# A change to a kernel

A Trainium2 kernel in raw Bass. Each change is traced through the code before it is run; then its result is given, and at the end why.

## The inputs

From the reference program:

~~~python
kernel_name = 'mk_vit_tower_cls_d1_tok_img768_r4_ca2e52'
~~~

The reference program's inputs, by name, type and shape:

~~~text
x: float32 [16, 3, 128, 128]
cls_tok: float32 [1, 1, 192]
L0_tok_pl_w: float32 [192, 3, 16, 16]
L0_tok_pl_b: float32 [192]
L0_tok_pl_dw: float32 [192, 1, 3, 3]
L0_tok_pl_pw: float32 [192, 192, 1, 1]
L0_tok_pl_pwb: float32 [192]
L0_tok_pg_w1: float32 [192, 768, 1, 1]
L0_tok_pg_b1: float32 [192]
L0_tok_pg_dw: float32 [192, 1, 3, 3]
L0_tok_pg_pw: float32 [192, 192, 1, 1]
L0_tok_pg_pwb: float32 [192]
L0_tok_pg_w2: float32 [192, 192, 1, 1]
L0_tok_pg_b2: float32 [192]
L0_tok_alpha: float32 [1, 192, 1, 1]
L0_tok_f1_dw: float32 [192, 1, 3, 3]
L0_tok_f1_pw: float32 [192, 192, 1, 1]
L0_tok_f1_pwb: float32 [192]
L0_tok_f2_dw: float32 [192, 1, 3, 3]
L0_tok_f2_pw: float32 [192, 192, 1, 1]
L0_tok_f2_pwb: float32 [192]
L0_tok_f3_dw: float32 [192, 1, 3, 3]
L0_tok_f3_pw: float32 [192, 192, 1, 1]
L0_tok_f3_pwb: float32 [192]
L0_tok_ln_g: float32 [192]
L0_tok_ln_b: float32 [192]
L0_tok_cls: float32 [1, 1, 192]
L0_attn_gamma: float32 [192]
L0_attn_beta: float32 [192]
L0_attn_w_qkv: float32 [2304, 192]
L0_attn_w_out: float32 [192, 768]
L0_attn_b_out: float32 [192]
L0_attn_sparsity: float32 []
L0_ffn_router_w: float32 [8, 192]
L0_ffn_Wg: float32 [8, 768, 192]
L0_ffn_Wu: float32 [8, 768, 192]
L0_ffn_Wd: float32 [8, 192, 768]
~~~

## The kernel

This version passes the check below. Parts that the changes do not touch are left out, as marked.

~~~python
from contextlib import ExitStack
import concourse.bass as bass
from concourse import mybir
F32 = mybir.dt.float32
F32R = mybir.dt.float32r
BF16 = mybir.dt.bfloat16
I32 = mybir.dt.int32
U32 = mybir.dt.uint32
ALU = mybir.AluOpType
ACT = mybir.ActivationFunctionType
AX = mybir.AxisListType
B, C, IMG, PATCH = 16, 3, 128, 16
G = IMG // PATCH
S = G * G
D = 192
HD = D // 2
NP_ = B * S
NT = NP_ + 2 * B
BH = B // 2
HALF = NP_ // 2
KC = C * PATCH * PATCH // 128
HEADS, DH = 12, 64
INNER = HEADS * DH
KEYS = S + 2
TT = 9
E, HID = 8, 4 * D
HC = HID // 128
EPS = 1e-5
PASSES = 5
ROWS = [128] * 8 + [NT - NP_]
ACT_TILES = (7, 5)
EARLY = 6
DVE_ROWS = 6
FREE0, FREE1 = 16512, 229344
PL_B, PL_PWB, PG_B1, PG_PWB, PG_B2, ALPHA, F1_PWB, F2_PWB = range(8)
# ... lines 36 to 47 stand in the diff
            for k in shape[1:]:
                n *= k
            n *= 2 if dt == BF16 else 4
            at = (plan[zone] + 31) // 32 * 32
            plan[zone] = at + n
            assert plan[zone] <= FREE1, (name, plan[zone])
            return nc.alloc_sbuf_tensor_at(name, list(shape), dt, offset=at)
        def sem(name):
            return ctx.enter_context(nc.semaphore(name))
        def due(v):
            return not (isinstance(v, int) and v <= 0)
        plan["kept"] = FREE0
        ident = place("kept", "ident", [128, 128], F32)
        ones = place("kept", "ones", [128, 128], F32)
# ... lines 62 to 74 left out
        wsum = place("kept", "wsum", [128, 2, 96], F32)
        wabs = place("kept", "wabs", [128, 2], F32)
        wscale = place("kept", "wscale", [128, 8], F32)
        qrank = place("kept", "qrank", [128, 7], F32)
        thr = place("kept", "thr", [128, TT], I32)
# ... lines 80 to 96 left out
        top8 = place("kept", "top8", [128, TT, 8], F32)
        idx8 = place("kept", "idx8", [128, TT, 8], U32)
        idxf = place("kept", "idxf", [128, TT, 2], F32)
# ... lines 100 to 106 stand in the diff
        patch = place("tok", "patch", [128, KC, NP_], F32)
        plw_sb = place("tok", "plw_sb", [128, KC, D], F32)
        wf_sb = place("tok", "wf_sb", [128, KC, D], F32)
        w1_sb = place("tok", "w1_sb", [128, 2, C * D], F32)
        haar_sb = place("tok", "haar_sb", [128, 2, 256], F32)
        padA = place("tok", "padA", [HD, 2, 2, G + 2, G + 2, BH], F32)
        padB = place("tok", "padB", [HD, 2, 2, G + 2, G + 2, BH], F32)
        dwA = place("tok", "dwA", [HD, 2, NP_], F32)
        dwB = place("tok", "dwB", [HD, 2, NP_], F32)
        loc = place("tok", "loc", [HD, 2, NP_], F32)
        g2 = place("tok", "g2", [HD, 2, NP_], F32)
# ... lines 118 to 141 stand in the diff
        OH = place("out", "OH", [128, HC, NT], F32R)
        OL = place("out", "OL", [128, HC, NT], F32R)
        assert plan["out"] <= plan["att"] - TT * INNER * 4
        O_AT = plan["att"] - TT * INNER * 4
        plan["moe"] = W0
# ... lines 147 to 166 left out
        PS = ctx.enter_context(nc.psum_tensor("PS", [128, 8, 512], F32))
        l_fold, l_plw, l_vecs, l_dws, l_pws = (sem(n) for n in ("l_fold", "l_plw", "l_vecs", "l_dws", "l_pws"))
        l_patch = [[sem(f"l_patch{h}{k}") for k in range(KC // 2)] for h in range(2)]
        l_wqkv, l_wout, l_ident, l_rows, l_cls, l_small = (
            sem(n) for n in ("l_wqkv", "l_wout", "l_ident", "l_rows", "l_cls", "l_small"))
        l_o = [sem(f"l_o{t}") for t in range(TT)]
        l_exp = sem("l_exp")
        pads_zero, h8_zero = sem("pads_zero"), sem("h8_zero")
        fold_done, fold_copied = sem("fold_done"), sem("fold_copied")
        tanh_done, gate_done = sem("tanh_done"), sem("gate_done")
        job_done, job_copied = sem("job_done"), sem("job_copied")
        tap_done, product_done, sum_done, mix_done = (sem(n) for n in ("tap_done", "product_done", "sum_done", "mix_done"))
        wsum_ready, wmean_ready, wmean_read = sem("wsum_ready"), sem("wmean_ready"), sem("wmean_read")
        dve_done = sem("dve_done")
        var_ready, std_ready = sem("var_ready"), sem("std_ready")
        abs_in, abs_done = sem("abs_in"), sem("abs_done")
        asum_set, far_ready, far_summed, below_done = (sem(n) for n in ("asum_set", "far_ready", "far_summed", "below_done"))
        lev_ready, signs_done = [sem("lev_ready0"), sem("lev_ready1")], [sem("signs_done0"), sem("signs_done1")]
# ... lines 185 to 195 stand in the diff
        x6_ready, xfT_done, xfh_done, xfl_done = (sem(n) for n in ("x6_ready", "xfT_done", "xfh_done", "xfl_done"))
        logits_done, diff_ready, exp2_done = sem("logits_done"), sem("diff_ready"), sem("exp2_done")
        router_split, lgT_done, lgT_copied, logits_read = (
            sem(n) for n in ("router_split", "lgT_done", "lgT_copied", "logits_read"))
        half_added = sem("half_added")
        w_hi, w_lo = sem("w_hi"), sem("w_lo")
        gu_done, silu_done, hp_done, hh_done, hl_done = (
            sem(n) for n in ("gu_done", "silu_done", "hp_done", "hh_done", "hl_done"))
        down_done, down_added = sem("down_done"), sem("down_added")
        stored = sem("stored")
        block = ctx.enter_context(nc.Block())
        JOBS = [("loc", 0), ("loc", 1), ("g", 0), (PW_PL, 0), ("g", 1), (PW_PG, 0), (PW_G2, 0), (PW_PL, 1), (PW_PG, 1),
# ... lines 208 to 227 left out
        def slot(h):
            return h % 2 * (HEADS // 2) + h // 2
        def patch_rows(b):
# ... lines 231 to 236 stand in the diff
        @block.sync
        def _(sp):
            sp.dma_start(haar_sb[:], haar).then_inc(l_fold, 16)
            sp.dma_start(w1_sb[:], w1t).then_inc(l_fold, 16)
            sp.dma_start(plw_sb[:], plw).then_inc(l_plw, 16)
            for h in range(2):
                for k in range(0, KC, 2):
                    c = slice(h * HALF, (h + 1) * HALF)
                    sp.dma_start(patch[:, k:k + 2, c], patches[:, k:k + 2, c]).then_inc(l_patch[h][k // 2], 16)
            def store_o(b, r):
                sp.wait_ge(o_ready, b + 1)
# ... lines 248 to 257 stand in the diff
                    sp.dma_start(O[0:ROWS[t], t, :], o_scr[t * 128:t * 128 + ROWS[t], :]).then_inc(l_o[t], 16)
            def load_expert(e):
                if due(3 * e):
                    sp.wait_ge(w_lo, 3 * e)
                sp.dma_start(raw_a[:], wgu_d[bass.ts(e, 1), 0:128, :].rearrange("e p n -> (e p) n")).then_inc(l_exp, 16)
                for half in range(2):
                    sp.dma_start(raw_b[64 * half:64 * half + 64, :],
                                 wgu_d[bass.ts(e, 1), 128:D, :].rearrange("e p n -> (e p) n")).then_inc(l_exp, 16)
                sp.dma_start(raw_d[:], wd_d[bass.ts(e, 1)].rearrange("e p c n -> (e p) c n")).then_inc(l_exp, 16)
# ... lines 267 to 278 left out
        def _(pool):
# ... lines 280 to 287 left out
            for half in range(2):
                pool.dma_start(router[64 * half:64 * half + 64, 1, :], router_d[128:D, :]).then_inc(l_small, 16)
# ... lines 290 to 292 left out
            for n in range(10):
                for tap in range(1, 9):
                    pool.wait_ge(product_done, 18 * n + 2 * tap + 2)
                    if due(8 * n + tap - 1):
                        pool.wait_ge(sum_done, 8 * n + tap - 1)
# ... lines 298 to 318 stand in the diff
                    if due(TT * (e - 1)):
                        pool.wait_ge(down_done, TT * (e - 1))
                pool.tensor_tensor(Wl[r][:], raw_a[:], Wh[r].bitcast(F32)[:], ALU.subtract).then_inc(w_lo, 1)
                pool.wait_ge(w_lo, 3 * e + 1)
                pool.tensor_tensor(Wm[r][64:128, :], raw_b[64:128, :], Wm[r].bitcast(F32)[64:128, :],
                                   ALU.subtract).then_inc(w_lo, 1)
                pool.wait_ge(w_lo, 3 * e + 2)
                pool.tensor_tensor(Dhl[r][:, :, D:2 * D], raw_d[:], Dhl[r].bitcast(F32)[:, :, 0:D], ALU.subtract).then_inc(w_lo, 1)
            rests(0, 0)
            rests(1, 1)
            with pool.Fori(1, E // 2) as j:
                rests(2 * j, 0)
                rests(2 * j + 1, 1)
        @block.scalar
# ... lines 333 to 339 stand in the diff
            act.activation(gate[:, 0, :], vecs[:, ALPHA, :], ACT.Tanh).then_inc(tanh_done, 1)
            act.wait_ge(fold_done, 1)
            for pc in range(2):
                act.activation(wf_sb[:, pc:pc + 3:2, :],
                               PS[:, 4 + 2 * pc, 0:2 * D].rearrange("p (c d) -> p c d", c=2), ACT.Copy).then_inc(fold_copied, 1)
                act.activation(wf_sb[:, 4 + pc, :], PS[:, 5 + 2 * pc, 0:D], ACT.Copy).then_inc(fold_copied, 1)
            act.wait_ge(pads_zero, 2)
            def copy_job(j):
                kind, h = JOBS[j]
# ... lines 349 to 351 left out
                for m in range(2):
                    ps = PS[0:HD, 2 * (j % 4) + m, :]
# ... lines 354 to 372 left out
            def products_of(n, first=0, last=9):
# ... lines 374 to 379 left out
                for tap in range(first, last):
                    if n and tap:
                        act.wait_ge(sum_done, 8 * (n - 1) + tap)
                    for m in range(2):
                        dst, src, w = tap_args(n, tap, m, DVE_ROWS, G)
                        if tap:
                            dst = products[:, tap - 1, m, :].rearrange("p (y n) -> p y n", y=G - DVE_ROWS)
# ... lines 387 to 399 left out
                act.activation(rstd[:, 1, :], rstd[:, 0, :], ACT.Sqrt).then_inc(std_ready, 1)
            for n in range(3):
                sqrt(n + 1)
# ... lines 403 to 409 stand in the diff
                    act.wait_ge(lev_ready[which], p + 1)
                    for t in range(ACT_TILES[which], TT):
                        i = p * (TT - ACT_TILES[which]) + t - ACT_TILES[which]
                        if i >= 2:
                            act.wait_ge(signs_done[which], i - 1)
                        act.activation(act_junk[0:ROWS[t], i % 2, 0:n], mag[0:ROWS[t], t, :], ACT.Sign,
                                       bias=lev[0:ROWS[t], t:t + 1], scale=-1.0,
                                       accum_out=signs[0:ROWS[t], t:t + 1]).then_inc(signs_done[which], 1)
            sign_counts(0, AB, D)
            for n in range(6):
# ... lines 420 to 468 stand in the diff
                    if due(TT * (e - 1)):
                        act.wait_ge(down_done, TT * (e - 1))
                act.activation(Wh[r][:], raw_a[:], ACT.Copy).then_inc(w_hi, 1)
                act.activation(Wm[r][:], raw_b[:], ACT.Copy).then_inc(w_hi, 1)
                act.activation(Dhl[r][:, :, 0:D], raw_d[:], ACT.Copy).then_inc(w_hi, 1)
# ... lines 474 to 526 left out
        def _(pe):
            pe.wait_ge(l_fold, 32)
            for pc in range(2):
                for bank, c0, n in ((4 + 2 * pc, 0, 2 * D), (5 + 2 * pc, 2 * D, D)):
                    for k in range(2):
                        mm = pe.matmul(PS[:, bank, 0:n], haar_sb[:, k, 128 * pc:128 * pc + 128],
# ... lines 533 to 535 left out
            for j, (kind, h) in enumerate(JOBS):
# ... lines 537 to 552 left out
                if kind == PW_F3:
                    src = dw_out[DW_F3]
                    for i in range(4):
                        t = 4 * h + i
                        for k in range(2):
                            mm = pe.matmul(PS[:, b0 + i // 2, (i % 2) * D:(i % 2) * D + D],
                                           src[:, k, t * 128:t * 128 + 128], pws[:, PW_F3, k, :],
                                           start=(k == 0), stop=(k == 1))
                elif kind in ("loc", "g"):
                    w = plw_sb if kind == "loc" else wf_sb
                    for k in range(KC):
                        if kind == "loc" and k % 2 == 0:
                            pe.wait_ge(l_patch[h][k // 2], 16)
                        for m in range(2):
                            mm = pe.matmul(PS[0:HD, b0 + m, :], w[:, k, m * HD:m * HD + HD], patch[:, k, c],
                                           start=(k == 0), stop=(k == KC - 1))
                else:
                    src = g2 if kind == PW_G2 else dw_out[pw_of[kind]]
                    for m in range(2):
                        for k in range(2):
                            mm = pe.matmul(PS[0:HD, b0 + m, :], pws[:, kind, k, m * HD:m * HD + HD], src[:, k, c],
                                           start=(k == 0), stop=(k == 1))
                mm.then_inc(job_done, 1)
# ... lines 576 to 582 stand in the diff
                pe.matmul(PS[:, 0, 0:1], ones[:], far[:], start=True, stop=True).then_inc(far_summed, 1)
            sum_far(0)
            pe.wait_ge(l_ident, 16)
# ... lines 586 to 627 stand in the diff
                    pe.wait_ge(pT_copied, b)
                for h in range(HEADS):
                    tr = pe.transpose(PS[0:KEYS, 4 + h // 6, (h % 6) * KEYS:(h % 6 + 1) * KEYS], p_sb[r][:, h, :],
                                      ident[0:KEYS, 0:KEYS])
# ... lines 632 to 661 stand in the diff
                pe.wait_ge(masked2, t + 1)
                if due(t - 2):
                    pe.wait_ge(ol_done, t - 2)
                for c in range(HC):
                    tr = pe.transpose(PS[:, 2 * (t % 3) + c // 3, (c % 3) * 128:(c % 3) * 128 + ROWS[t]],
                                      O[0:ROWS[t], t, 128 * c:128 * c + 128], ident[0:ROWS[t], 0:ROWS[t]])
                tr.then_inc(oT_done, 1)
            def project(t):
# ... lines 670 to 673 left out
                for c in range(HC):
                    for x in (OH, OL):
                        mm = pe.matmul(PS[0:ROWS[t], 6 + t % 2, 0:D], x[:, c, t * 128:t * 128 + ROWS[t]], Tout[:, c, :],
# ... lines 677 to 686 left out
            for t in range(TT):
                if due(t - 3):
                    pe.wait_ge(xfl_done, t - 3)
                for c in range(2):
                    tr = pe.transpose(PS[:, t % 4, 128 * c:128 * c + ROWS[t]], X6[0:ROWS[t], t, 128 * c:128 * c + 128],
# ... lines 692 to 696 left out
            for n in range(3):
                cs = slice(352 * n, 352 * n + 352)
                ps = PS[0:E, 5 + n, 0:352]
# ... lines 700 to 704 left out
            def turn_logits():
                pe.wait_ge(lgT_copied, 3)
                for t in range(TT):
                    tr = pe.transpose(PS[0:ROWS[t], 6, E * t:E * t + E], lgT[:, t * 128:t * 128 + ROWS[t]], ident[0:E, 0:E])
                tr.then_inc(logits_done, 1)
            def gate_up(e2, k):
                r, n = k // 3, k % 3
                cs, w = moe_columns(n), BLOCKS[n][2]
# ... lines 713 to 715 left out
                for m in range(HC):
# ... lines 717 to 722 left out
                    for side in range(2):
                        c0 = side * HID + 128 * m
                        ps = PS[:, 2 * (i % 3) + side, 0:w]
# ... lines 726 to 729 left out
                        mm = pe.matmul(ps, Wm[r][0:64, c0:c0 + 128], XFl[0:64, 1, cs], start=False, stop=True)
                    mm.then_inc(gu_done, 1)
            def down(e2, k):
# ... lines 733 to 738 left out
                for i in range(3):
# ... lines 740 to 744 left out
                    cs = slice(128 * i, 128 * i + ROWS[t])
                    ps = PS[0:ROWS[t], 6 + d % 2, 0:2 * D]
                    for m in range(HC):
                        both = (ps, hH[k % 2][:, m, cs], Dhl[r][:, m, :])
                        rest = (ps[:, 0:D], hL[k % 2][:, m, cs], Dhl[r][:, m, 0:D])
                        for n_, mm_ in enumerate((both, rest) if m < HC - 1 else (rest, both)):
                            mm = pe.matmul(*mm_, start=(m == 0 and n_ == 0), stop=(m == HC - 1 and n_ == 1))
# ... lines 752 to 764 left out
        def _(dve):
            count = [0]
            def link(*steps):
                for ins in steps:
                    count[0] += 1
                    ins.then_inc(dve_done, 1)
                dve.wait_ge(dve_done, count[0])
# ... lines 772 to 781 stand in the diff
            dve.tensor_reduce(wabs[:, 1:2], wsum[:, 1, 0:24], AX.X, ALU.add).then_inc(wsum_ready, 1)
            dve.wait_ge(tanh_done, 1)
            dve.tensor_scalar(gate[:, 1, :], gate[:, 0, :], 1.0, 0.5, ALU.add, ALU.mult).then_inc(gate_done, 1)
            dve.wait_ge(gate_done, 1)
            dve.tensor_scalar(gate[:, 2, :], gate[:, 1, :], -1.0, 1.0, ALU.mult, ALU.add).then_inc(gate_done, 1)
            dve.tensor_tensor(gate[:, 3, :], gate[:, 1, :], vecs[:, PG_B2, :], ALU.mult).then_inc(gate_done, 1)
            dve.wait_ge(wmean_ready, 1)
            dve.tensor_scalar(wscale[:, 0:1], PS[:, 7, 0:1], 1.0 / (3 * INNER * D), None, ALU.mult).then_inc(wmean_read, 1)
            dve.tensor_scalar(wscale[:, 1:2], PS[:, 7, 1:2], 1.0 / (INNER * D), None, ALU.mult).then_inc(wmean_read, 1)
            dve.wait_ge(wmean_read, 2)
            link(dve.tensor_scalar(wscale[:, 2:4], wscale[:, 0:2], 1e-8, 0.5, ALU.add, ALU.mult))
            link(dve.scalar_tensor_tensor(wscale[:, 4:5], wscale[:, 0:1], wscale[:, 0:1], wscale[:, 0:1],
                                          ALU.mult, ALU.bypass))
            link(dve.tensor_scalar(wscale[:, 4:5], wscale[:, 4:5], float(DH) ** -0.5, None, ALU.mult))
# ... lines 796 to 803 stand in the diff
            link(dve.scalar_tensor_tensor(Tout[:].rearrange("p c n -> p (c n)"), flat, wscale[:, 3:4],
                                          neg1[:, 0:HC * D], ALU.is_gt, ALU.subtract))
            dve.wait_ge(l_dws, 16)
            def depthwise(n):
                for tap in range(9):
                    for m in range(2):
                        if due(18 * n + 2 * tap + m - 1):
                            dve.wait_ge(tap_done, 18 * n + 2 * tap + m - 1)
                        dst, src, w = tap_args(n, tap, m, 0, DVE_ROWS)
                        if tap == 0:
                            dve.tensor_scalar(dst, src, w, None, ALU.mult).then_inc(tap_done, 1)
# ... lines 815 to 831 left out
            def row(n, k):
                return rows[:, n, :].unsqueeze(1).to_broadcast([128, k, D])
# ... lines 834 to 863 left out
            norm(H, H, 8)
            link(dve.tensor_tensor(H[:, 0:8, :], H[:, 0:8, :], row(LN_G, 8), ALU.mult))
            link(dve.tensor_tensor(H[:, 0:8, :], H[:, 0:8, :], row(LN_B, 8), ALU.add))
# ... lines 867 to 874 stand in the diff
            dve.tensor_tensor(router_l[:], router[:, 0, :], router_h.bitcast(F32)[:, 0, :], ALU.subtract).then_inc(router_split, 1)
            dve.tensor_tensor(router_h[64:128, 1, :], router[64:128, 1, :], router_h.bitcast(F32)[64:128, 1, :],
                              ALU.subtract).then_inc(router_split, 1)
            for k, n in ((1, D), (2, INNER)):
# ... lines 879 to 905 left out
            def select(which, mag, n, k, start, slope):
# ... lines 907 to 960 left out
                link(dve.tensor_copy(far_i[0:1, :], PS[0:1, 0, 0:1]))
                left = dve.value_load(far_i[0:1, 0:1], min_val=0, max_val=NT)
                with dve.If(left > 0):
# ... lines 964 to 998 stand in the diff
                    dve.wait_ge(exp_done, b)
                dve.tensor_tensor(s_sb[:].rearrange("p (k h) n -> p k h n", k=2), sc,
                                  m.unsqueeze(3).to_broadcast([KEYS, 2, 6, KEYS]), ALU.subtract).then_inc(shifted, 1)
# ... lines 1002 to 1008 stand in the diff
                    if due(16 * b - 16 * r):
                        dve.wait_ge(o_stored[r], 16 * b - 16 * r)
                dve.tensor_tensor(o_b[r][:].rearrange("p (k h) d -> p k h d", k=2), pv[:, :, :, 0:DH],
# ... lines 1012 to 1030 stand in the diff
            select(1, OA, INNER, 2, 1.74, 0.489)
            for t in range(TT):
                p = ROWS[t]
                dve.scalar_tensor_tensor(O[0:p, t, :], OA[0:p, t, :], thr.bitcast(F32)[0:p, t:t + 1], O[0:p, t, :],
                                         ALU.is_ge, ALU.mult).then_inc(masked2, 1)
            def rest_o(t):
                dve.wait_ge(oh_done, t + 1)
                cs = slice(t * 128, t * 128 + ROWS[t])
# ... lines 1039 to 1055 left out
            for t in range(TT):
                dve.wait_ge(xfh_done, t + 1)
                cs = slice(t * 128, t * 128 + ROWS[t])
# ... lines 1059 to 1137 left out
def kernel(**inputs):
# ... lines 1139 to 1142 left out
    tok = {k[7:]: v for k, v in a.items() if k.startswith("L0_tok_")}
# ... lines 1144 to 1151 left out
    arrays = {
# ... lines 1153 to 1156 left out
        "haar": c(haar_matrix(np).astype(np.float32).reshape(2, 128, 256).transpose(1, 0, 2)),
        "ident": np.eye(128, dtype=np.float32),
        "vecs": c(vecs.reshape(8, 2, HD).transpose(2, 0, 1)),
        "dws": c(dws.reshape(2, HD, 5, 9).transpose(1, 0, 2, 3)),
# ... lines 1161 to 1167 stand in the diff
        "wgu": c(wgu),
        "wd": c(a["L0_ffn_Wd"].transpose(0, 2, 1).reshape(E, HC, 128, D).transpose(0, 2, 1, 3)),
    }
# ... lines 1171 to 1176 left out
~~~

## The check

Each version is built for the chip and then run in the instruction-level simulator with its race detector on. The run must end, and the outputs must be finite and agree with the reference within bounds. A version can fail by a data race, a semaphore race, a deadlock, NaN or inf, wrong values, a read of memory that it has not written, or a refusal by the build. The simulator fills memory that was never written with NaN and refuses most reads of bytes that still belong to an earlier tile.

## Change 1, to the kernel above

~~~diff
--- before.py
+++ after.py
@@ -36,12 +36,15 @@
 F3_PWB, LN_G, LN_B, GAMMA, BETA, B_OUT, CLS0, CLS1 = range(8)
 DW_PL, DW_PG, DW_F1, DW_F2, DW_F3 = range(5)
 PW_PL, PW_PG, PW_G2, PW_F1, PW_F2, PW_F3 = range(6)
+V_TILES = [0, 1, 2, 3, 8, 4, 5, 6, 7]
+V_FIRST = 5
 BLOCKS = [(0, 3, 384), (3, 3, 384), (6, 3, NT - 768)]
 def build_tower(nc, patches, plw, w1t, haar, ident_d, vecs_d, dws_d, pws_d, rows_d, sparsity, wqkv_d, wout_d,
                 router_d, iota_d, wgu_d, wd_d, out):
     ctx = ExitStack()
     with ctx:
         o_scr = nc.dram_tensor("o_scratch", (NT, INNER), F32, kind="Internal").ap()
+        v_scr = nc.dram_tensor("v_scratch", (NT, HEADS * (DH + 1)), F32, kind="Internal").ap()
         plan = {}
         def place(zone, name, shape, dt):
             n = 1
@@ -100,7 +103,7 @@
         topw = place("kept", "topw", [128, 4, TT], F32)
         wsel = place("kept", "wsel", [128, 2, TT, E], F32)
         wE = place("kept", "wE", [128, TT, E], F32)
-        Tqkv = place("kept", "Tqkv", [HD, 2, 3 * INNER], F32R)
+        Tqkv = place("kept", "Tqkv", [128, 2, 3 * INNER], F32R)
         Tout = place("kept", "Tout", [128, HC, D], F32R)
         W0 = plan["kept"]
         plan["tok"] = W0
@@ -118,24 +121,24 @@
         t1 = place("tok", "t1", [HD, 2, NP_], F32)
         pws = place("tok", "pws", [HD, 6, 2, D], F32)
         products = place("tok", "products", [HD, 8, 2, (G - DVE_ROWS) * G * BH], F32)
-        wq_raw = place("tok", "wq_raw", [HD, 2, 3 * INNER], F32)
+        wq_raw = place("tok", "wq_raw", [128, 2, 3 * INNER], F32)
         wo_raw = place("tok", "wo_raw", [128, HC, D], F32)
         neg1 = place("tok", "neg1", [128, 3 * INNER], F32)
         plan["att"] = W0
-        Z = place("att", "Z", [128, TT, D], F32)
+        Z = place("att", "Z", [128, TT, 256], F32)
         AB = place("att", "AB", [128, TT, D], F32)
-        XH = place("att", "XH", [HD, 2, NT], F32R)
-        XL = place("att", "XL", [HD, 2, NT], F32R)
+        XH = place("att", "XH", [128, 2, NT], F32R)
+        XL = place("att", "XL", [128, NT], F32R)
         QKT = place("att", "QKT", [128, 12, NT], F32)
         qk_b = [place("att", f"qk_b{r}", [128, 12, KEYS], F32) for r in range(2)]
-        xh_b = [place("att", f"xh_b{r}", [HD, 2, KEYS], F32R) for r in range(2)]
-        xl_b = [place("att", f"xl_b{r}", [HD, 2, KEYS], F32R) for r in range(2)]
         v_b = [place("att", f"v_b{r}", [KEYS, HEADS, DH + 1], F32) for r in range(2)]
         s_sb = place("att", "s_sb", [KEYS, HEADS, KEYS], F32)
         p_sb = [place("att", f"p_sb{r}", [KEYS, HEADS, KEYS], F32) for r in range(2)]
-        pT_sb = place("att", "pT_sb", [KEYS, HEADS, KEYS], F32)
+        pT_sb = [place("att", f"pT_sb{r}", [KEYS, HEADS, KEYS], F32) for r in range(2)]
         o_b = [place("att", f"o_b{r}", [KEYS, HEADS, DH], F32) for r in range(2)]
-        mx = place("att", "mx", [KEYS, 2, HEADS], F32)
+        mx = place("att", "mx", [KEYS, 4, HEADS], F32)
+        plan["values"] = plan["att"]
+        vt = place("values", "vt", [128, TT, HEADS, DH + 1], F32)
         O = place("att", "O", [128, TT, INNER], F32)
         plan["out"] = W0
         OA = place("out", "OA", [128, TT, INNER], F32)
@@ -185,11 +188,14 @@
         count_done = [[sem(f"count_done{w}{p}") for p in range(PASSES)] for w in range(2)]
         bit_step = [sem("bit_step0"), sem("bit_step1")]
         masked1, xT_done, xh_done, xl_done = (sem(n) for n in ("masked1", "xT_done", "xh_done", "xl_done"))
-        qk_done, qk_copied_a, qk_copied_d = sem("qk_done"), sem("qk_copied_a"), sem("qk_copied_d")
-        qkb_ready, xb_ready = sem("qkb_ready"), sem("xb_ready")
-        scores_done, v_done, pT_done, pv_done = (sem(n) for n in ("scores_done", "v_done", "pT_done", "pv_done"))
+        ones_set = sem("ones_set")
+        qkv_done, qkv_copied_a, qkv_copied_d = sem("qkv_done"), sem("qkv_copied_a"), sem("qkv_copied_d")
+        v_stored = [sem("v_stored0"), sem("v_stored1")]
+        qkb_ready = sem("qkb_ready")
+        v_loaded = [sem("v_loaded0"), sem("v_loaded1")]
+        scores_done, pT_done, pv_done = (sem(n) for n in ("scores_done", "pT_done", "pv_done"))
         max_done, shifted, exp_done = sem("max_done"), sem("shifted"), sem("exp_done")
-        pT_copied, v_copied, recip_done, o_ready = (sem(n) for n in ("pT_copied", "v_copied", "recip_done", "o_ready"))
+        pT_copied, recip_done, o_ready = (sem(n) for n in ("pT_copied", "recip_done", "o_ready"))
         o_stored = [sem("o_stored0"), sem("o_stored1")]
         masked2, oT_done, oh_done, ol_done = (sem(n) for n in ("masked2", "oT_done", "oh_done", "ol_done"))
         proj_done, proj_added = sem("proj_done"), sem("proj_added")
@@ -231,6 +237,8 @@
             return bass.DynSlice(b + (b // BH) * (HALF - BH), S, step=BH)
         def batch_cols(t, b):
             return t[:, :, patch_rows(b)], t[:, :, NP_:NT].rearrange("p c (k b) -> p c k b", k=2)[:, :, :, bass.ts(b, 1)]
+        def qkv_bank(i):
+            return (6 + i) % 8
         def moe_columns(n):
             t0, nt, w = BLOCKS[n]
             return slice(t0 * 128, t0 * 128 + w)
@@ -248,10 +256,29 @@
                 sp.dma_start(o_scr[patch_rows(b), :], o_b[r][0:S].rearrange("p h d -> p (h d)")).then_inc(o_stored[r], 16)
                 sp.dma_start(o_scr[NP_:NT, :].rearrange("(k b) n -> k b n", k=2)[:, bass.ts(b, 1), :],
                              o_b[r][S:KEYS].rearrange("p h d -> p (h d)").unsqueeze(1)).then_inc(o_stored[r], 16)
+            def load_v(b, r):
+                if due(b - 1):
+                    sp.wait_ge(pv_done, b - 1)
+                sp.dma_start(v_b[r][0:S].rearrange("p h d -> p (h d)"), v_scr[patch_rows(b), :]).then_inc(v_loaded[r], 16)
+                sp.dma_start(v_b[r][S:KEYS].rearrange("p h d -> p (h d)").unsqueeze(1),
+                             v_scr[NP_:NT, :].rearrange("(k b) n -> k b n", k=2)[:, bass.ts(b, 1), :]).then_inc(v_loaded[r], 16)
+            for i, t in enumerate(V_TILES):
+                sp.wait_ge(qkv_copied_a, i + 1)
+                sp.wait_ge(qkv_copied_d, i + 1)
+                sp.dma_start(v_scr[t * 128:t * 128 + ROWS[t], :], vt[0:ROWS[t], t].rearrange("p h d -> p (h d)"))\
+                  .then_inc(v_stored[i // V_FIRST], 16)
+            sp.wait_ge(v_stored[0], 16 * V_FIRST)
+            load_v(0, 0)
+            load_v(1, 1)
+            sp.wait_ge(v_stored[1], 16 * (TT - V_FIRST))
             for half in range(2):
-                with sp.Fori(half * (BH // 2), (half + 1) * (BH // 2)) as j:
-                    store_o(2 * j, 0)
-                    store_o(2 * j + 1, 1)
+                with sp.Fori(half * (BH // 2), (half + 1) * (BH // 2) - half) as j:
+                    for r in range(2):
+                        store_o(2 * j + r, r)
+                        load_v(2 * j + 2 + r, r)
+                if half:
+                    store_o(B - 2, 0)
+                    store_o(B - 1, 1)
                 sp.wait_ge(o_stored[0], 16 * BH * (half + 1))
                 sp.wait_ge(o_stored[1], 16 * BH * (half + 1))
                 for t in range(4 * half, 4 * half + 4 + half):
@@ -298,21 +325,6 @@
                     f, h = DWS[n]
                     dst = dw_out[f][:, :, h * HALF + DVE_ROWS * G * BH:(h + 1) * HALF]
                     pool.tensor_tensor(dst, dst, products[:, tap - 1], ALU.add).then_inc(sum_done, 1)
-            def x_copies(b, r):
-                if due(b - 1):
-                    pool.wait_ge(v_done, b - 1)
-                for src, dst in ((XH, xh_b[r]), (XL, xl_b[r])):
-                    a, c = batch_cols(src.bitcast(F32), b)
-                    pool.tensor_copy(dst[:, :, 0:S], a)
-                    last = pool.tensor_copy(dst[:, :, S:KEYS].unsqueeze(3), c)
-                last.then_inc(xb_ready, 1)
-            pool.wait_ge(xh_done, 6)
-            pool.wait_ge(xl_done, 6)
-            x_copies(0, 0)
-            x_copies(1, 1)
-            with pool.Fori(1, B // 2) as j:
-                x_copies(2 * j, 0)
-                x_copies(2 * j + 1, 1)
             def rests(e, r):
                 pool.wait_ge(w_hi, 3 * (e + 1))
                 if not (isinstance(e, int) and e < 2):
@@ -333,7 +345,9 @@
         def _(act):
             act.dma_start(vecs[:], vecs_d).then_inc(l_vecs, 16)
             act.dma_start(dws[:], dws_d).then_inc(l_dws, 16)
-            act.dma_start(wq_raw[:], wqkv_d).then_inc(l_wqkv, 16)
+            act.dma_start(wq_raw[:, 0, :], wqkv_d[0:128, :]).then_inc(l_wqkv, 16)
+            for half in range(2):
+                act.dma_start(wq_raw[64 * half:64 * half + 64, 1, :], wqkv_d[128:D, :]).then_inc(l_wqkv, 16)
             act.dma_start(wo_raw[:], wout_d).then_inc(l_wout, 16)
             act.dma_start(pws[:], pws_d).then_inc(l_pws, 16)
             act.wait_ge(l_vecs, 16)
@@ -403,7 +417,7 @@
             act.wait_ge(abs_in, 1)
             act.wait_ge(asum_set, 1)
             for t in range(TT):
-                act.activation(AB[0:ROWS[t], t, :], Z[0:ROWS[t], t, :], ACT.Abs,
+                act.activation(AB[0:ROWS[t], t, :], Z[0:ROWS[t], t, 0:D], ACT.Abs,
                                accum_out=asum[0:ROWS[t], t:t + 1]).then_inc(abs_done, 1)
             def sign_counts(which, mag, n):
                 for p in range(PASSES - 1):
@@ -420,49 +434,48 @@
                 g, c = n // 2, n % 2
                 w = 512 if g < 2 else 32
                 act.wait_ge(xT_done, n + 1)
-                act.activation(XH[:, c, 512 * g:512 * g + w], PS[0:HD, 3 * c + g, 0:w], ACT.Copy).then_inc(xh_done, 1)
+                act.activation(XH[:, c, 512 * g:512 * g + w], PS[:, 3 * c + g, 0:w], ACT.Copy).then_inc(xh_done, 1)
+            act.wait_ge(ones_set, 1)
+            for i, t in enumerate(V_TILES):
+                act.wait_ge(qkv_done, 2 * i + 1)
+                act.activation(vt[0:ROWS[t], t, 0:6, 0:DH],
+                               PS[0:ROWS[t], qkv_bank(2 * i), 0:6 * DH].rearrange("p (h d) -> p h d", h=6),
+                               ACT.Copy).then_inc(qkv_copied_a, 1)
             for q in range(0, 36, 2):
-                act.wait_ge(qk_done, q + 1)
-                act.activation(QKT[:, q // 3, 352 * (q % 3):352 * (q % 3) + 352], PS[:, (6 + q) % 8, 0:352],
-                               ACT.Copy).then_inc(qk_copied_a, 1)
-            def copy_pT(b):
+                act.wait_ge(qkv_done, 2 * TT + q + 1)
+                act.activation(QKT[:, q // 3, 352 * (q % 3):352 * (q % 3) + 352], PS[:, qkv_bank(2 * TT + q), 0:352],
+                               ACT.Copy).then_inc(qkv_copied_a, 1)
+            def copy_pT(b, r):
                 act.wait_ge(pT_done, b + 1)
-                if due(b):
-                    act.wait_ge(pv_done, b)
-                act.activation(pT_sb[:].rearrange("p (k h) n -> p k h n", k=2),
+                if due(b - 1):
+                    act.wait_ge(pv_done, b - 1)
+                act.activation(pT_sb[r][:].rearrange("p (k h) n -> p k h n", k=2),
                                PS[0:KEYS, 4:6, 0:6 * KEYS].rearrange("p k (h n) -> p k h n", h=6),
                                ACT.Copy).then_inc(pT_copied, 1)
-            def copy_v(b, r):
-                act.wait_ge(v_done, b + 1)
-                if due(b - 1):
-                    act.wait_ge(pv_done, b - 1)
-                act.activation(v_b[r][:, :, 0:DH].rearrange("p (k h) d -> p k h d", k=2),
-                               PS[0:KEYS, 2:4, 0:384].rearrange("p k (h d) -> p k h d", h=6),
-                               ACT.Copy).then_inc(v_copied, 1)
             def exp(b, r):
                 act.wait_ge(shifted, b + 1)
                 if due(b - 1):
                     act.wait_ge(pT_done, b - 1)
                 act.activation(p_sb[r][:], s_sb[:], ACT.Exp, scale=wscale[0:KEYS, 4:5]).then_inc(exp_done, 1)
-            copy_v(0, 0)
-            copy_v(1, 1)
             exp(0, 0)
-            copy_pT(0)
+            copy_pT(0, 0)
             exp(1, 1)
             def magnitudes(tiles):
                 for t in tiles:
                     act.wait_ge(l_o[t], 16)
                     act.activation(OA[0:ROWS[t], t, :], O[0:ROWS[t], t, :], ACT.Abs,
                                    accum_out=asum[0:ROWS[t], t:t + 1]).then_inc(abs_done, 1)
-            for first, end in ((1, EARLY), (EARLY, B // 2)):
+            def act_images(j):
+                for k in range(2):
+                    copy_pT(2 * j + (k - 1), 1 - k)
+                    exp(2 * j + k, k)
+            act_images(1)
+            for first, end in ((2, EARLY), (EARLY, B // 2)):
                 with act.Fori(first, end) as j:
-                    for k in range(2):
-                        copy_pT(2 * j + (k - 1))
-                        copy_v(2 * j + k, k)
-                        exp(2 * j + k, k)
+                    act_images(j)
                 if end == EARLY:
                     magnitudes(range(4))
-            copy_pT(B - 1)
+            copy_pT(B - 1, 1)
             def highs(e, r):
                 act.wait_ge(l_exp, 64 * (e + 1))
                 if not (isinstance(e, int) and e < 2):
@@ -576,7 +589,7 @@
                 if j == 0:
                     pe.wait_ge(wsum_ready, 2)
                     pe.wait_ge(fold_copied, 4)
-                    pe.matmul(PS[:, 7, 0:1], ones[0:HD, :], wabs[0:HD, 0:1], start=True, stop=True)
+                    pe.matmul(PS[:, 7, 0:1], ones[:, :], wabs[:, 0:1], start=True, stop=True)
                     pe.matmul(PS[:, 7, 1:2], ones[:, :], wabs[:, 1:2], start=True, stop=True).then_inc(wmean_ready, 1)
             def sum_far(which):
                 pe.wait_ge(far_ready, which + 1)
@@ -586,42 +599,42 @@
             for g in range(3):
                 for c in range(2):
                     for t in range(4 * g, min(4 * g + 4, TT)):
-                        pe.wait_ge(masked1, t + 1)
-                        tr = pe.transpose(PS[0:HD, 3 * c + g, (t % 4) * 128:(t % 4) * 128 + ROWS[t]],
-                                          Z[0:ROWS[t], t, c * HD:c * HD + HD], ident[0:ROWS[t], 0:ROWS[t]])
+                        pe.wait_ge(masked1, TT + t + 1)
+                        tr = pe.transpose(PS[:, 3 * c + g, (t % 4) * 128:(t % 4) * 128 + ROWS[t]],
+                                          Z[0:ROWS[t], t, c * 128:c * 128 + 128], ident[0:ROWS[t], 0:ROWS[t]])
                     tr.then_inc(xT_done, 1)
             pe.wait_ge(xh_done, 6)
             pe.wait_ge(xl_done, 6)
-            for q in range(36):
-                m, n = q // 3, q % 3
-                if due((q - 8) // 2 + 1):
-                    pe.wait_ge(qk_copied_a if q % 2 == 0 else qk_copied_d, (q - 8) // 2 + 1)
-                for c in range(2):
-                    for x in (XH, XL):
-                        mm = pe.matmul(PS[:, (6 + q) % 8, 0:352], Tqkv[:, c, 128 * m:128 * m + 128],
-                                       x[:, c, 352 * n:352 * n + 352], start=(c == 0 and x is XH), stop=(c == 1 and x is XL))
-                mm.then_inc(qk_done, 1)
+            for i in range(2 * TT + 36):
+                if due((i - 8) // 2 + 1):
+                    pe.wait_ge(qkv_copied_a if i % 2 == 0 else qkv_copied_d, (i - 8) // 2 + 1)
+                if i < 2 * TT:
+                    t, k = V_TILES[i // 2], i % 2
+                    ts = slice(t * 128, t * 128 + ROWS[t])
+                    ps = PS[0:ROWS[t], qkv_bank(i), 0:6 * DH]
+                    cs = slice(2 * INNER + 384 * k, 2 * INNER + 384 * k + 384)
+                    pe.matmul(ps, XH[:, 0, ts], Tqkv[:, 0, cs], start=True, stop=False)
+                    pe.matmul(ps, XL[:, ts], Tqkv[:, 0, cs], start=False, stop=False)
+                    mm = pe.matmul(ps, XH[:, 1, ts], Tqkv[:, 1, cs], start=False, stop=True)
+                else:
+                    m, n = (i - 2 * TT) // 3, (i - 2 * TT) % 3
+                    ts = slice(352 * n, 352 * n + 352)
+                    ps = PS[:, qkv_bank(i), 0:352]
+                    cs = slice(128 * m, 128 * m + 128)
+                    pe.matmul(ps, Tqkv[:, 0, cs], XH[:, 0, ts], start=True, stop=False)
+                    pe.matmul(ps, Tqkv[:, 0, cs], XL[:, ts], start=False, stop=False)
+                    mm = pe.matmul(ps, Tqkv[:, 1, cs], XH[:, 1, ts], start=False, stop=True)
+                mm.then_inc(qkv_done, 1)
             def scores(b, r):
                 pe.wait_ge(qkb_ready, b + 1)
-                if due(b):
-                    pe.wait_ge(shifted, b)
+                if due(b - 1):
+                    pe.wait_ge(shifted, b - 1)
                 for h in range(HEADS):
                     p = 64 * (h % 2)
-                    mm = pe.matmul(PS[0:KEYS, h % 2, (h // 2) * KEYS:(h // 2 + 1) * KEYS],
+                    mm = pe.matmul(PS[0:KEYS, 2 * r + h % 2, (h // 2) * KEYS:(h // 2 + 1) * KEYS],
                                    qk_b[r][p:p + 64, h // 2, :], qk_b[r][p:p + 64, 6 + h // 2, :],
                                    start=True, stop=True)
                 mm.then_inc(scores_done, 1)
-            def values(b, r):
-                pe.wait_ge(xb_ready, b + 1)
-                if due(b):
-                    pe.wait_ge(v_copied, b)
-                for k in range(2):
-                    for c in range(2):
-                        for x in (xh_b, xl_b):
-                            mm = pe.matmul(PS[0:KEYS, 2 + k, 0:384], x[r][:, c, :],
-                                           Tqkv[:, c, 2 * INNER + 384 * k:2 * INNER + 384 * k + 384],
-                                           start=(c == 0 and x is xh_b), stop=(c == 1 and x is xl_b))
-                mm.then_inc(v_done, 1)
             def transposed(b, r):
                 pe.wait_ge(exp_done, b + 1)
                 if due(b):
@@ -632,30 +645,28 @@
                 tr.then_inc(pT_done, 1)
             def weighted(b, r):
                 pe.wait_ge(pT_copied, b + 1)
-                pe.wait_ge(v_copied, b + 1)
+                pe.wait_ge(v_loaded[r], 16 * (b - r) + 32)
                 if due(b):
                     pe.wait_ge(o_ready, b)
                 for h in range(HEADS):
-                    mm = pe.matmul(PS[0:KEYS, 6 + h // 6, (h % 6) * (DH + 1):(h % 6 + 1) * (DH + 1)], pT_sb[:, slot(h), :],
+                    mm = pe.matmul(PS[0:KEYS, 6 + h // 6, (h % 6) * (DH + 1):(h % 6 + 1) * (DH + 1)], pT_sb[r][:, slot(h), :],
                                    v_b[r][:, h, :], start=True, stop=True)
                 mm.then_inc(pv_done, 1)
-            pe.wait_ge(qk_copied_a, 17)
-            pe.wait_ge(qk_copied_d, 17)
-            values(0, 0)
-            pe.wait_ge(qk_copied_a, 18)
-            pe.wait_ge(qk_copied_d, 18)
+            pe.wait_ge(qkv_copied_a, TT + 18)
+            pe.wait_ge(qkv_copied_d, TT + 18)
             scores(0, 0)
-            values(1, 1)
             scores(1, 1)
             transposed(0, 0)
-            weighted(0, 0)
-            with pe.Fori(1, B // 2) as j:
+            def pe_images(j):
                 for k in range(2):
                     scores(2 * j + k, k)
                     transposed(2 * j + (k - 1), 1 - k)
-                    values(2 * j + k, k)
-                    weighted(2 * j + (k - 1), 1 - k)
+                    weighted(2 * j + (k - 2), k)
+            pe_images(1)
+            with pe.Fori(2, B // 2) as j:
+                pe_images(j)
             transposed(B - 1, 1)
+            weighted(B - 2, 0)
             weighted(B - 1, 1)
             pe.wait_ge(o_ready, B)
             def turn_o(t):
@@ -772,10 +783,13 @@
             link(dve.memset(ones[:], 1.0))
             dve.memset(asum[:], 1.0).then_inc(asum_set, 1)
             link(dve.memset(wabs[:], 0.0))
-            dve.wait_ge(l_wqkv, 16)
-            link(dve.tensor_reduce(wsum[0:HD, 0, :], wq_raw[:].rearrange("p c (a n) -> p (c a) n", n=48), AX.X, ALU.add,
-                                   apply_absolute_value=True))
-            dve.tensor_reduce(wabs[0:HD, 0:1], wsum[0:HD, 0, :], AX.X, ALU.add).then_inc(wsum_ready, 1)
+            dve.wait_ge(l_wqkv, 48)
+            link(dve.memset(wsum[64:128, 0, 48:96], 0.0),
+                 dve.tensor_reduce(wsum[:, 0, 0:48], wq_raw[:, 0, :].rearrange("p (a n) -> p a n", n=48), AX.X, ALU.add,
+                                   apply_absolute_value=True),
+                 dve.tensor_reduce(wsum[0:64, 0, 48:96], wq_raw[0:64, 1, :].rearrange("p (a n) -> p a n", n=48), AX.X,
+                                   ALU.add, apply_absolute_value=True))
+            dve.tensor_reduce(wabs[:, 0:1], wsum[:, 0, :], AX.X, ALU.add).then_inc(wsum_ready, 1)
             dve.wait_ge(l_wout, 16)
             link(dve.tensor_reduce(wsum[:, 1, 0:24], wo_raw[:].rearrange("p c (a n) -> p (c a) n", n=48), AX.X, ALU.add,
                                    apply_absolute_value=True))
@@ -796,8 +810,8 @@
             link(dve.tensor_tensor(wscale[:, 5:6], wscale[:, 0:1], wscale[:, 1:2], ALU.mult))
             link(dve.tensor_scalar(wscale[:, 6:8], wscale[:, 2:4], -1.0, None, ALU.mult))
             for c in range(2):
-                link(dve.tensor_scalar(neg1[0:HD, :], wq_raw[:, c, :], wscale[0:HD, 6:7], None, ALU.is_lt))
-                link(dve.scalar_tensor_tensor(Tqkv[:, c, :], wq_raw[:, c, :], wscale[0:HD, 2:3], neg1[0:HD, :],
+                link(dve.tensor_scalar(neg1[:], wq_raw[:, c, :], wscale[:, 6:7], None, ALU.is_lt))
+                link(dve.scalar_tensor_tensor(Tqkv[:, c, :], wq_raw[:, c, :], wscale[:, 2:3], neg1[:],
                                               ALU.is_gt, ALU.subtract))
             flat = wo_raw[:].rearrange("p c n -> p (c n)")
             link(dve.tensor_scalar(neg1[:, 0:HC * D], flat, wscale[:, 7:8], None, ALU.is_lt))
@@ -867,8 +881,8 @@
             dve.wait_ge(l_cls, 32)
             norm(H, Z, TT)
             norm(Z, Z, TT)
-            link(dve.tensor_tensor(Z[:], Z[:], row(GAMMA, TT), ALU.mult))
-            dve.tensor_tensor(Z[:], Z[:], row(BETA, TT), ALU.add).then_inc(abs_in, 1)
+            link(dve.tensor_tensor(Z[:, :, 0:D], Z[:, :, 0:D], row(GAMMA, TT), ALU.mult))
+            dve.tensor_tensor(Z[:, :, 0:D], Z[:, :, 0:D], row(BETA, TT), ALU.add).then_inc(abs_in, 1)
             dve.wait_ge(l_small, 80)
             dve.tensor_copy(router_h[:], router[:]).then_inc(router_split, 1)
             dve.wait_ge(router_split, 1)
@@ -964,35 +978,49 @@
                     select_by_bits(bit_step[which], mag, n, k)
             dve.wait_ge(abs_done, TT)
             select(0, AB, D, 1, 1.43, 0.566)
-            for t in range(TT):
-                p = ROWS[t]
-                dve.scalar_tensor_tensor(Z[0:p, t, :], AB[0:p, t, :], thr.bitcast(F32)[0:p, t:t + 1], Z[0:p, t, :],
-                                         ALU.is_ge, ALU.mult).then_inc(masked1, 1)
+            for dst, src in ((slice(D, 256), slice(128, D)), (slice(0, D), slice(0, D))):
+                if dst.start == 0:
+                    dve.wait_ge(masked1, TT)
+                for t in range(TT):
+                    p = ROWS[t]
+                    dve.scalar_tensor_tensor(Z[0:p, t, dst], AB[0:p, t, src], thr.bitcast(F32)[0:p, t:t + 1],
+                                             Z[0:p, t, src], ALU.is_ge, ALU.mult).then_inc(masked1, 1)
             for n in range(6):
                 g, c = n // 2, n % 2
                 w = 512 if g < 2 else 32
+                cs = slice(512 * g, 512 * g + w)
                 dve.wait_ge(xh_done, n + 1)
-                dve.tensor_tensor(XL[:, c, 512 * g:512 * g + w], PS[0:HD, 3 * c + g, 0:w],
-                                  XH.bitcast(F32)[:, c, 512 * g:512 * g + w], ALU.subtract).then_inc(xl_done, 1)
+                if c == 0:
+                    dve.tensor_tensor(XL[:, cs], PS[:, g, 0:w], XH.bitcast(F32)[:, 0, cs], ALU.subtract).then_inc(xl_done, 1)
+                else:
+                    dve.tensor_tensor(XH[64:128, 1, cs], PS[64:128, 3 + g, 0:w], XH.bitcast(F32)[64:128, 1, cs],
+                                      ALU.subtract).then_inc(xl_done, 1)
+            dve.memset(vt[:, :, :, DH:DH + 1], 1.0).then_inc(ones_set, 1)
+            dve.wait_ge(ones_set, 1)
+            for i, t in enumerate(V_TILES):
+                dve.wait_ge(qkv_done, 2 * i + 2)
+                dve.tensor_copy(vt[0:ROWS[t], t, 6:12, 0:DH],
+                                PS[0:ROWS[t], qkv_bank(2 * i + 1), 0:6 * DH].rearrange("p (h d) -> p h d", h=6))\
+                   .then_inc(qkv_copied_d, 1)
+            for q in range(1, 36, 2):
+                dve.wait_ge(qkv_done, 2 * TT + q + 1)
+                dve.tensor_copy(QKT[:, q // 3, 352 * (q % 3):352 * (q % 3) + 352], PS[:, qkv_bank(2 * TT + q), 0:352])\
+                   .then_inc(qkv_copied_d, 1)
             link(dve.tensor_tensor(H[:], H[:], row(B_OUT, TT), ALU.add))
-            for r in range(2):
-                link(dve.memset(v_b[r][:, :, DH:DH + 1], 1.0))
-            for q in range(1, 36, 2):
-                dve.wait_ge(qk_done, q + 1)
-                dve.tensor_copy(QKT[:, q // 3, 352 * (q % 3):352 * (q % 3) + 352], PS[:, (6 + q) % 8, 0:352])\
-                   .then_inc(qk_copied_d, 1)
-            dve.wait_ge(qk_copied_a, 18)
-            dve.wait_ge(qk_copied_d, 18)
+            dve.wait_ge(qkv_copied_a, TT + 18)
+            dve.wait_ge(qkv_copied_d, TT + 18)
             def qk_copies(b, r):
                 if due(b - 1):
                     dve.wait_ge(scores_done, b - 1)
                 a, c = batch_cols(QKT, b)
                 dve.tensor_copy(qk_b[r][:, :, 0:S], a)
                 dve.tensor_copy(qk_b[r][:, :, S:KEYS].unsqueeze(3), c).then_inc(qkb_ready, 1)
-            def shift(b):
+            def shift(b, r):
                 dve.wait_ge(scores_done, b + 1)
-                sc = PS[0:KEYS, 0:2, 0:6 * KEYS].rearrange("p k (h n) -> p k h n", h=6)
-                m = mx[:, 0, :].rearrange("p (k h) -> p k h", k=2)
+                sc = PS[0:KEYS, 2 * r:2 * r + 2, 0:6 * KEYS].rearrange("p k (h n) -> p k h n", h=6)
+                m = mx[:, r, :].rearrange("p (k h) -> p k h", k=2)
+                if due(b - 1):
+                    dve.wait_ge(shifted, b - 1)
                 dve.tensor_reduce(m, sc, AX.X, ALU.max).then_inc(max_done, 1)
                 dve.wait_ge(max_done, b + 1)
                 if due(b):
@@ -1002,7 +1030,9 @@
             def normalize(b, r):
                 dve.wait_ge(pv_done, b + 1)
                 pv = PS[0:KEYS, 6:8, 0:6 * (DH + 1)].rearrange("p k (h d) -> p k h d", h=6)
-                rc = mx[:, 1, :].rearrange("p (k h) -> p k h", k=2)
+                rc = mx[:, 2 + r, :].rearrange("p (k h) -> p k h", k=2)
+                if due(b - 1):
+                    dve.wait_ge(o_ready, b - 1)
                 dve.reciprocal(rc.unsqueeze(3), pv[:, :, :, DH:DH + 1]).then_inc(recip_done, 1)
                 dve.wait_ge(recip_done, b + 1)
                 if not (isinstance(b, int) and b < 2):
@@ -1012,19 +1042,25 @@
                                   rc.unsqueeze(3).to_broadcast([KEYS, 2, 6, DH]), ALU.mult).then_inc(o_ready, 1)
             qk_copies(0, 0)
             qk_copies(1, 1)
-            shift(0)
+            shift(0, 0)
             qk_copies(2, 0)
-            shift(1)
-            normalize(0, 0)
-            with dve.Fori(1, B // 2 - 1) as j:
+            shift(1, 1)
+            def dve_images(j):
                 for k in range(2):
-                    qk_copies(2 * j + k + 1, 1 - k)
-                    shift(2 * j + k)
-                    normalize(2 * j + (k - 1), 1 - k)
+                    if k:
+                        qk_copies(2 * j + 2, 0)
+                    else:
+                        qk_copies(2 * j + 1, 1)
+                    shift(2 * j + k, k)
+                    normalize(2 * j + (k - 2), k)
+            dve_images(1)
+            with dve.Fori(2, B // 2 - 1) as j:
+                dve_images(j)
             qk_copies(B - 1, 1)
-            shift(B - 2)
+            shift(B - 2, 0)
+            normalize(B - 4, 0)
+            shift(B - 1, 1)
             normalize(B - 3, 1)
-            shift(B - 1)
             normalize(B - 2, 0)
             normalize(B - 1, 1)
             dve.wait_ge(abs_done, 2 * TT)
@@ -1161,7 +1197,7 @@
         "pws": c(pws.reshape(6, 2, HD, D).transpose(2, 0, 1, 3)),
         "rows": c(rows),
         "sparsity": c(a["L0_attn_sparsity"].reshape(1)),
-        "wqkv": c(a["L0_attn_w_qkv"].T.reshape(2, HD, 3 * INNER).transpose(1, 0, 2)),
+        "wqkv": c(a["L0_attn_w_qkv"].T),
         "wout": c(a["L0_attn_w_out"].T.reshape(HC, 128, D).transpose(1, 0, 2)),
         "router": c(a["L0_ffn_router_w"].T),
         "iota": c(np.tile(np.arange(E, dtype=np.float32), (128, 1))),
~~~

### Trace

1. Hunks in order.
- `V_TILES`, `V_FIRST`, new DRAM `v_scr`.
- `Tqkv` and `wq_raw` go to 128 partitions. `Z` widens to 256 columns, `XH` becomes [128,2,NT] and `XL` [128,NT]. `pT_sb` doubles, `mx` gets 4 rows, and `vt` is placed in zone "values" at the address where `O` starts.
- Semaphores `ones_set`, `qkv_*`, `v_stored`, `v_loaded`; `qkv_bank(i) = (6+i)%8`.
- SP: `load_v`, stores of `vt`, reshaped loop.
- Pool: `x_copies` is removed, with its waits on `v_done`, `xh_done`, `xl_done`.
- ACT: three `wq_raw` DMAs, `vt` copies, `copy_pT(b, r)`, `copy_v` removed.
- PE: 128-row mean matmul and transposes, 54 qkv groups, scores in banks `2*r + h%2`, `values` removed, `weighted` delayed by one image.
- DVE: new `wsum`, duplicate columns of `Z`, `vt` ones and copies, `shift(b, r)`, `normalize` delayed.
- Host: `wqkv` becomes [192, 2304].

2. Space. "tok" places `wq_raw` with the same free size, so it does not grow. "att" per partition: Z 9216, AB 6912, XH 8448, XL 4224, QKT 50688, qk_b 6336, v_b 6240, s_sb 3168, p_sb 6336, pT_sb 6336, o_b 6144, mx 192, O 27648, about 141.9 KB. Before: about 142.6 KB with xh_b and xl_b. `vt` is 9·780·4 = 28080 bytes, 432 more than `O`, running past the end of "att". `plan["att"]` still ends at `O`, so `O_AT` keeps its meaning. The total is no larger than before.

3. Weights. `l_wqkv` gets 3·16 = 48, the value DVE waits for. `wsum[:,0,0:48]` covers rows 0:128 and `wsum[0:64,0,48:96]` rows 128:192, while the memset zeroes `wsum[64:128,0,48:96]`. The three writes are disjoint and `link` waits for all. Each weight is counted once, which fits `1/(3*INNER*D)`. `Tqkv[:,1,:]` holds rows 128:192 twice.

4. `Z` and the contraction. The first pass writes `Z[..,192:256]` from columns 128:192, increments 1 to 9. `dve.wait_ge(masked1, TT)` precedes the in-place pass, and PE waits for `TT + t + 1`. Transpose c=1 reads columns 128:256, all written for rows 0:ROWS[t]. DVE then overwrites `XH[64:128,1,cs]` with the low part after `xh_done`. The three matmuls give hi0 + lo0 + (hi1 on 0:64, lo1 on 64:128), the full product. The body of `norm` is left out, so its handling of the wider `Z` is not judged.

5. qkv groups. i=0 uses bank 6, i=8 bank 6 again and waits `qkv_copied_a` ≥ 1; i=9 waits `qkv_copied_d` ≥ 1. ACT increments 9 + 18 = 27 times for even i, DVE 27 times for odd i. With q odd, i = 18+q is odd, matching. i=53 waits for d ≥ 23, the copy of i=45, same bank 3. Banks 0 to 5 are first reused at i=2, after `xh_done` and `xl_done` reached 6. PE waits for both counts at 27 before scores.

6. `vt` to `v_scr`. Store i waits for both copy counts ≥ i+1, and both copiers waited on `ones_set`. `v_stored[0]` gets five stores (tiles 0 to 3 and 8), 80. Image b<8 reads rows b+8k < 512 and two of rows 1024 to 1055, all in those tiles. The wait on `v_stored[1]` ≥ 64 stands before the loop, which first reaches image 8. `O` overlays `vt`: its loads come later on SP, after both waits. Uninitialised rows 32:128 of tile 8 are not stored.

7. `v_b`. `load_v(b)` waits `pv_done` ≥ b−1, the end of `weighted(b-2)`, last reader of `v_b[r]`. `weighted(b)` waits 16(b−r)+32: b=0 gives 32, b=2 gives 64, b=15 gives 256 after eight loads. `load_v(b+2)` is issued only after `weighted(b)` has completed, so no later increment can meet the wait. The SP loop stores images 0 to 7 and loads 2 to 9, then stores 8 to 13 and loads 10 to 15, then stores 14 and 15. Counts agree with `o_stored` 128 and 256.

8. Deadlock? PE: s0 s1 t0, s2 t1 w0, s3 t2 w1, up to s15 t14 w13, t15 w14 w15. DVE: qk0 qk1 sh0 qk2 sh1, qk3 sh2 n0, qk4 sh3 n1, and so on to qk15 sh14 n12 sh15 n13 n14 n15. ACT: e0 c0 e1, c1 e2, c2 e3, to c15. s2 needs qk2 and sh0; qk3 needs s1; sh2 needs s2 and e1; c2 needs t2 and w0; w1 needs n0; n2 needs store 0. Every need lies earlier. `magnitudes(range(4))` follows e11 and needs stores of images 0 to 7, whose n7 follows sh9, needing e8. In between SP does `load_v(9)` on `pv_done` ≥ 8. No cycle forms.

9. PSUM in attention. `scores(b)` writes banks 2r, 2r+1 after `shifted` ≥ b−1, the subtract of image b−2, last reader of those banks. Banks 4, 5 are guarded by `pT_copied` ≥ b, banks 6, 7 by `o_ready` ≥ b. `pT_sb[r]` is rewritten after `pv_done` ≥ b−1. Concurrent engines use different banks, as the Trainium skill, "PSUM — Partial Sum Buffer", demands.

10. `mx` on DVE. Row r is rewritten after `shifted` ≥ b−1, row 2+r after `o_ready` ≥ b−1. Both same-engine hazards carry a wait. `s_sb` keeps its `exp_done` guard. `qk_copies(b)` waits `scores_done` ≥ b−1, the reader of `qk_b[r]`.

11. `OA` lies at `W0`: tiles 0 to 3 take 12288 bytes, over `Z` (9216) and part of `AB` (to 16128). Both are dead after the transposes. Tiles 4 to 8 reach 27648, into `XH`, read last by the qkv matmuls, long finished. With `x_copies` gone nothing in attention reads `XH`.

12. Removed Pool waits. Pool goes from its sums to `rests`, which begins with `w_hi` ≥ 3(e+1), raised by ACT after attention. The dropped waits guarded only the removed copies.

13. Moved `H` add. It now follows the QKT copies, linked as before; earlier writers of `H` were linked or are covered by `dve.wait_ge(l_cls, 32)`. The `vt` memset writes bytes past the old layout shift: `vt` overlays "tok" tiles, whose last uses precede the norm that `masked1` depends on. `v_b` ones now arrive by DMA from `vt` column 64.

14. Loop expressions. `2*j + (k-2)` with j ≥ 2 is nonnegative; j=1 runs with Python integers, where `due` skips zero waits. In the SP loop `b - 1` is at least 1.

15. Weighing. No fault follows from the printed lines. The riskiest new access is the overlay of `O` on `vt` together with the DRAM round trip, closed by `sp.wait_ge(v_stored[0], 16 * V_FIRST)` and `sp.wait_ge(v_stored[1], 16 * (TT - V_FIRST))`. The remaining uncertainty lies in the unprinted `norm` and zone "moe". The version should pass.

Verdict before the run: it passes the check (chance of passing: 72 in 100).

### Result

The version passed the check.

## Why change 1 passed

A near version failed with a data race:

~~~text
RaceCondition: Single-core race (core 0)
WRITE(Z_111) without proper synchronization with prior op READ(Z_111) which is DVE instruction #449, but this WRITE is only synchronized with DVE instructions through #448.
Prior Instruction I-5269 : DVE TensorScalarPtr out=[dt.float32@Z_111_set+192:[[2304, 128], [1, 64]]] in=[dt.float32@AB_112_set+128:[[1728, 128], [1, 64]], dt.float32@thr_68_set:[[9, 128], [1, 1]], dt.float32@Z_111_set+128:[[2304, 128], [1, 64]]] op0=AluOpType.is_ge reverse0=False op1=AluOpType.mult reverse1=False apply_transpose=False is_tensor_scalar_addr=False is_scalar_tensor_tensor=True is_tensor_tensor_scan=False negate_second_output=False  update:S[masked1]++1
[cut]
~~~

From that version to this one (the hunks that bear on the fault; 7 others are left out):

~~~diff
--- before.py
+++ after.py
@@ -597,5 +600,5 @@
                 for c in range(2):
                     for t in range(4 * g, min(4 * g + 4, TT)):
-                        pe.wait_ge(masked1, 2 * t + 2)
+                        pe.wait_ge(masked1, TT + t + 1)
                         tr = pe.transpose(PS[:, 3 * c + g, (t % 4) * 128:(t % 4) * 128 + ROWS[t]],
                                           Z[0:ROWS[t], t, c * 128:c * 128 + 128], ident[0:ROWS[t], 0:ROWS[t]])
@@ -973,7 +979,9 @@
             dve.wait_ge(abs_done, TT)
             select(0, AB, D, 1, 1.43, 0.566)
-            for t in range(TT):
-                p = ROWS[t]
-                for dst, src in ((slice(D, 256), slice(128, D)), (slice(0, D), slice(0, D))):
+            for dst, src in ((slice(D, 256), slice(128, D)), (slice(0, D), slice(0, D))):
+                if dst.start == 0:
+                    dve.wait_ge(masked1, TT)
+                for t in range(TT):
+                    p = ROWS[t]
                     dve.scalar_tensor_tensor(Z[0:p, t, dst], AB[0:p, t, src], thr.bitcast(F32)[0:p, t:t + 1],
                                              Z[0:p, t, src], ALU.is_ge, ALU.mult).then_inc(masked1, 1)
~~~

The weakest place is the masking of `Z` on VectorE. The first pass reads `Z[0:p, t, 128:D]` and writes it to columns 192:256. The second pass overwrites `Z[0:p, t, 0:D]` in place, including those source columns. `dve.wait_ge(masked1, TT)` holds the second pass until all nine first-pass instructions have completed, and only they can raise `masked1` to 9. The PE follows the new count with `pe.wait_ge(masked1, TT + t + 1)`, 10 to 18.

The near version issued both instructions back to back per tile with no wait. Its message names I-5269, which reads `Z_111_set+128` and writes `Z_111_set+192`, 64 columns at row pitch 2304 = 9·256: the first-pass instruction of tile 0. The racing write is cut from the message and is likely the in-place instruction right after it. The original kernel had one in-place instruction per tile, so no such pair existed.

The deciding rule comes from the message: a VectorE write needs a wait or an explicit drain after an earlier VectorE instruction that reads the same bytes, even though both are on the same engine. The Trainium skill, "VectorE: DVE Perf Modes", reports stale data for an unguarded read after a write on this engine and does not cover a write after a read. The effect on a chip is not run.

The trace in hindsight. Step 4 decided it: it quoted `dve.wait_ge(masked1, TT)` and the PE wait, though it did not name the write after read that the line closes. Step 15 ranked the overlay of `O` on `vt` above it.

Step 11 is false in "Tiles 4 to 8 reach 27648, into `XH`": `XH` spans 16128 to 24576, so `OA` runs through it into `XL` (24576 to 28800). The same qkv matmuls read `XL` last.

Steps 12 and 13 rested on left-out lines: the calls of `highs` and the last uses of the "tok" tiles. The result settles those, and the doubts on `norm` and zone "moe", for the simulator only.

To carry over. When a change adds a VectorE instruction that copies out of columns which a later in-place VectorE instruction overwrites, check for a wait on the reader's completion between the two. Then recount the other engines' waits on that semaphore for the new order of increments.
